# First raw-Bass version of the fused audio tower: deformable tokenizer, attention and mixture-of-experts on five hand-synchronised engines, with rolled unit loops

A Trainium2 kernel in raw Bass, reviewed for correctness before it was run.

## The reference

~~~python
import numpy as np
import jax
import jax.numpy as jnp
def _softmax(x, axis=-1):
    return jax.nn.softmax(x, axis=axis)
def _gelu(x):
    return jax.nn.gelu(x, approximate=True)
def _silu(x):
    return jax.nn.silu(x)
def _sigmoid(x):
    return jax.nn.sigmoid(x)
def _layernorm(x, axis=-1, eps=1e-05):
    m = jnp.mean(x, axis=axis, keepdims=True)
    v = jnp.var(x, axis=axis, keepdims=True)
    return (x - m) / jnp.sqrt(v + eps)
def _scatter_add(tgt, idx, src, axis=0):
    return tgt.at[idx].add(src)
def _segment_sum(src, seg, n):
    return jax.ops.segment_sum(src, seg, n)
kernel_name = 'mk_audio_tower_d1_tok_audfeat512_r4_ddf76b'
def setup_inputs(seed: int=0):
    np.random.seed(seed)
    _w = jnp.asarray
    def _rec_inputs():
        import jax
        import jax.numpy as jnp
        _rk = jax.random.key(seed)
        x = -0.00042137 + 0.99996 * jax.random.normal(jax.random.fold_in(_rk, 1), (128, 750, 64), jnp.float32)
        return x
    x = _rec_inputs()
    def _L0_tok_setup():
        import jax, jax.numpy as jnp
        import numpy as np
        import math
        B, L, C_IN = (64, 792, 64)
        D_MODEL, K = (128, 16)
        W = L // K
        def _positional(S, d, dtype):
            pos = jnp.arange(S, dtype=jnp.float32)[:, None]
            div = jnp.exp(jnp.arange(0, d, 2, dtype=jnp.float32) * (-math.log(10000.0) / d))
            pe = jnp.zeros((S, d), jnp.float32)
            pe = pe.at[:, 0::2].set(jnp.sin(pos * div))
            pe = pe.at[:, 1::2].set(jnp.cos(pos * div))
            return pe.astype(dtype)
        def _gather_cols(xt, idx, L_):
            b, c = (xt.shape[0], xt.shape[1])
            valid = (idx >= 0) & (idx < L_)
            idxc = jnp.clip(idx, 0, L_ - 1).reshape(b, 1, -1)
            g = jnp.take_along_axis(xt, jnp.broadcast_to(idxc, (b, c, idxc.shape[-1])), axis=2)
            g = g.reshape(b, c, idx.shape[1], idx.shape[2])
            return jnp.where(valid[:, None], g, 0.0)
        key = jax.random.key(seed)
        ks = jax.random.split(key, 6)
        fan_in = C_IN * K
        std = math.sqrt(2.0 / (1 + 0.01 ** 2) / fan_in)
        return {'x': jax.random.normal(ks[0], (B, L, C_IN), jnp.float32), 'w_off': jax.random.normal(ks[1], (2 * K, C_IN, K), jnp.float32) * std, 'b_off': jax.random.normal(ks[2], (2 * K,), jnp.float32) * 0.02, 'w_def': jax.random.normal(ks[3], (D_MODEL, C_IN, K), jnp.float32) * std, 'b_def': jax.random.normal(ks[4], (D_MODEL,), jnp.float32) * 0.02, 'cls_token': jax.random.normal(ks[5], (1, 1, D_MODEL), jnp.float32)}
    _L0_tok_all = _L0_tok_setup()
    _L0_tok_in = {k: v for k, v in _L0_tok_all.items() if k in ('w_off', 'b_off', 'w_def', 'b_def', 'cls_token')}
    del _L0_tok_all
    def _L0_attn_setup():
        import jax, jax.numpy as jnp
        import numpy as np
        B, S, E, H = (4, 256, 128, 16)
        key = jax.random.key(seed)
        ks = jax.random.split(key, 6)
        return {'x': jax.random.normal(ks[0], (B, S, E), dtype=jnp.float32), 'Wq': jax.random.normal(ks[1], (E, E), dtype=jnp.float32) * E ** (-0.5), 'Wk': jax.random.normal(ks[2], (E, E), dtype=jnp.float32) * E ** (-0.5), 'Wv': jax.random.normal(ks[3], (E, E), dtype=jnp.float32) * E ** (-0.5), 'W1': jax.random.normal(ks[4], (H, 2 * E), dtype=jnp.float32) * (2 * E) ** (-0.5), 'b1': jnp.zeros((H,), dtype=jnp.float32), 'W2': jax.random.normal(ks[5], (1, H), dtype=jnp.float32) * H ** (-0.5), 'b2': jnp.zeros((1,), dtype=jnp.float32)}
    _L0_attn_all = _L0_attn_setup()
    _L0_attn_in = {k: v for k, v in _L0_attn_all.items() if k in ('Wq', 'Wk', 'Wv', 'W1', 'b1', 'W2', 'b2')}
    del _L0_attn_all
    def _L0_ffn_setup():
        import jax, jax.numpy as jnp
        import numpy as np
        B, S, H, E, K, DF, SH = (8, 1024, 128, 8, 2, 128, 128)
        key = jax.random.key(seed)
        ks = jax.random.split(key, 10)
        n = lambda i, shape, sc: jax.random.normal(ks[i], shape, jnp.float32) * sc
        return {'hidden_states': n(0, (B, S, H), 1.0), 'gate_w': n(1, (E, H), 0.05), 'w1': n(2, (E, H, DF), 0.05), 'b1': n(3, (E, DF), 0.01), 'w2': n(4, (E, DF, H), 0.05), 'b2': n(5, (E, H), 0.01), 'sw1': n(6, (H, SH), 0.05), 'sb1': n(7, (SH,), 0.01), 'sw2': n(8, (SH, H), 0.05), 'sb2': n(9, (H,), 0.01)}
    _L0_ffn_all = _L0_ffn_setup()
    _L0_ffn_in = {k: v for k, v in _L0_ffn_all.items() if k in ('gate_w', 'w1', 'b1', 'w2', 'b2', 'sw1', 'sb1', 'sw2', 'sb2')}
    del _L0_ffn_all
    return {'x': x, 'L0_tok_w_off': _L0_tok_in['w_off'], 'L0_tok_b_off': _L0_tok_in['b_off'], 'L0_tok_w_def': _L0_tok_in['w_def'], 'L0_tok_b_def': _L0_tok_in['b_def'], 'L0_tok_cls_token': _L0_tok_in['cls_token'], 'L0_attn_Wq': _L0_attn_in['Wq'], 'L0_attn_Wk': _L0_attn_in['Wk'], 'L0_attn_Wv': _L0_attn_in['Wv'], 'L0_attn_W1': _L0_attn_in['W1'], 'L0_attn_b1': _L0_attn_in['b1'], 'L0_attn_W2': _L0_attn_in['W2'], 'L0_attn_b2': _L0_attn_in['b2'], 'L0_ffn_gate_w': _L0_ffn_in['gate_w'], 'L0_ffn_w1': _L0_ffn_in['w1'], 'L0_ffn_b1': _L0_ffn_in['b1'], 'L0_ffn_w2': _L0_ffn_in['w2'], 'L0_ffn_b2': _L0_ffn_in['b2'], 'L0_ffn_sw1': _L0_ffn_in['sw1'], 'L0_ffn_sb1': _L0_ffn_in['sb1'], 'L0_ffn_sw2': _L0_ffn_in['sw2'], 'L0_ffn_sb2': _L0_ffn_in['sb2']}
def reference(x, L0_tok_w_off, L0_tok_b_off, L0_tok_w_def, L0_tok_b_def, L0_tok_cls_token, L0_attn_Wq, L0_attn_Wk, L0_attn_Wv, L0_attn_W1, L0_attn_b1, L0_attn_W2, L0_attn_b2, L0_ffn_gate_w, L0_ffn_w1, L0_ffn_b1, L0_ffn_w2, L0_ffn_b2, L0_ffn_sw1, L0_ffn_sb1, L0_ffn_sw2, L0_ffn_sb2):
    import jax
    import jax.numpy as jnp
    def _L0_tok_ref(x, w_off, b_off, w_def, b_def, cls_token):
        import jax, jax.numpy as jnp
        import numpy as np
        import math
        B, L, C_IN = (64, 792, 64)
        D_MODEL, K = (128, 16)
        W = L // K
        def _positional(S, d, dtype):
            pos = jnp.arange(S, dtype=jnp.float32)[:, None]
            div = jnp.exp(jnp.arange(0, d, 2, dtype=jnp.float32) * (-math.log(10000.0) / d))
            pe = jnp.zeros((S, d), jnp.float32)
            pe = pe.at[:, 0::2].set(jnp.sin(pos * div))
            pe = pe.at[:, 1::2].set(jnp.cos(pos * div))
            return pe.astype(dtype)
        def _gather_cols(xt, idx, L_):
            b, c = (xt.shape[0], xt.shape[1])
            valid = (idx >= 0) & (idx < L_)
            idxc = jnp.clip(idx, 0, L_ - 1).reshape(b, 1, -1)
            g = jnp.take_along_axis(xt, jnp.broadcast_to(idxc, (b, c, idxc.shape[-1])), axis=2)
            g = g.reshape(b, c, idx.shape[1], idx.shape[2])
            return jnp.where(valid[:, None], g, 0.0)
        b, l, c = x.shape
        w = l // K
        xr = x[:, :w * K, :].reshape(b, w, K, c)
        off = jnp.einsum('bwkc,ock->bow', xr, w_off) + b_off[None, :, None]
        dy = off[:, 0::2]
        dx = off[:, 1::2]
        base = (jnp.arange(w)[None, :] * K + jnp.arange(K)[:, None]).astype(x.dtype)
        px = base[None] + dx
        x0 = jnp.floor(px)
        frac = px - x0
        x0i = x0.astype(jnp.int32)
        xt = x.transpose(0, 2, 1)
        v0 = _gather_cols(xt, x0i, l)
        v1 = _gather_cols(xt, x0i + 1, l)
        wy = jnp.maximum(0.0, 1.0 - jnp.abs(dy))
        val = wy[:, None] * ((1.0 - frac)[:, None] * v0 + frac[:, None] * v1)
        out = jnp.einsum('bckw,dck->bwd', val, w_def) + b_def
        tok = jnp.concatenate([jnp.broadcast_to(cls_token, (b, 1, D_MODEL)), out], axis=1)
        pe = _positional(w + 1, D_MODEL, tok.dtype)
        return tok + pe[None]
    def _L0_attn_ref(x, Wq, Wk, Wv, W1, b1, W2, b2):
        import jax, jax.numpy as jnp
        import numpy as np
        B, S, E, H = (4, 256, 128, 16)
        embed_dim = x.shape[-1]
        Q = jnp.einsum('bse,oe->bso', x, Wq)
        K = jnp.einsum('bse,oe->bso', x, Wk)
        V = jnp.einsum('bse,oe->bso', x, Wv)
        scores = jnp.einsum('bqe,bke->bqk', Q, K) / jnp.sqrt(jnp.float32(embed_dim))
        W1q, W1k = (W1[:, :embed_dim], W1[:, embed_dim:])
        hq = jnp.einsum('bqe,he->bqh', Q, W1q)
        hk = jnp.einsum('bke,he->bkh', K, W1k)
        hid = jnp.tanh(hq[:, :, None, :] + hk[:, None, :, :] + b1)
        est = jnp.einsum('bqkh,h->bqk', hid, W2[0]) + b2[0]
        attn = jax.nn.softmax(scores + est, axis=-1)
        return jnp.einsum('bqk,bke->bqe', attn, V)
    def _L0_ffn_ref(hidden_states, gate_w, w1, b1, w2, b2, sw1, sb1, sw2, sb2):
        import jax, jax.numpy as jnp
        import numpy as np
        B, S, H, E, K, DF, SH = (8, 1024, 128, 8, 2, 128, 128)
        x = hidden_states
        xf = x.reshape(-1, x.shape[-1])
        T = xf.shape[0]
        scores = jax.nn.softmax(xf @ gate_w.T, axis=-1)
        topk_w, topk_i = jax.lax.top_k(scores, K)
        topk_w = topk_w / (topk_w.sum(-1, keepdims=True) + 1e-20)
        combine = jnp.zeros((T, E), xf.dtype).at[jnp.arange(T)[:, None], topk_i].add(topk_w)
        h1 = jax.nn.relu(jnp.einsum('th,ehf->tef', xf, w1) + b1)
        eo = jnp.einsum('tef,efh->teh', h1, w2) + b2
        y = jnp.einsum('te,teh->th', combine, eo)
        shared = jax.nn.relu(xf @ sw1 + sb1) @ sw2 + sb2
        return (y + shared).reshape(x.shape)
    h = _L0_tok_ref(x, L0_tok_w_off, L0_tok_b_off, L0_tok_w_def, L0_tok_b_def, L0_tok_cls_token)
    h = h + _L0_attn_ref(_layernorm(h, axis=-1), L0_attn_Wq, L0_attn_Wk, L0_attn_Wv, L0_attn_W1, L0_attn_b1, L0_attn_W2, L0_attn_b2)
    h = h + _L0_ffn_ref(_layernorm(h, axis=-1), L0_ffn_gate_w, L0_ffn_w1, L0_ffn_b1, L0_ffn_w2, L0_ffn_b2, L0_ffn_sw1, L0_ffn_sb1, L0_ffn_sw2, L0_ffn_sb2)
    return h
_drawn_inputs = setup_inputs
def setup_inputs(seed=0):
    import zlib
    import numpy as np
    out = dict(_drawn_inputs(seed))
    spreads = {'L0_attn_b1': (0.0, 0.8)}
    factors = {'L0_ffn_b1': 21.913, 'L0_ffn_b2': 8.0, 'L0_ffn_sb1': 8.0, 'L0_ffn_sb2': 5.523}
    for name, (base, spread) in spreads.items():
        noise = np.random.default_rng([zlib.crc32(name.encode()), seed]).standard_normal(out[name].shape)
        drawn = base * np.exp(spread * noise) if base else spread * noise
        out[name] = jnp.asarray(drawn.astype(out[name].dtype))
    for name, factor in factors.items():
        out[name] = (out[name] * factor).astype(out[name].dtype)
    return out
~~~

## The kernel

A first version; none has passed the check yet.

The kernel runs the whole tower on one core in 16 units of 8 batches. Each unit goes from offset prediction and gathered two-tap interpolation through additive-plus-dot attention to a top-2 expert layer. Activations stay feature-major in SBUF, the eight PSUM banks are assigned by hand, and every engine has its own stream with explicit semaphores. The tokenizer front end works two units ahead of the main body. `steps` writes the first pair of units out, rolls the middle in `Fori`, and peels the last pairs where look-ahead must stop.

~~~python
import concourse.bass as bass
from concourse import mybir
from contextlib import ExitStack
B, L, C = 128, 750, 64
K = 16
W = L // K
D = 128
S = W + 1
NB = 8
UNITS = B // NB
WT = [16, 16, 14]
W0 = [0, 16, 32]
NT = [NB * w for w in WT]
T0 = [0, 128, 256]
TOK = NB * W
COLS = NB * S
KP = K // 2
H = 16
E = 8
RT = 94
RN = COLS // RT
QG = 12
EPS = 1e-5
ROUND = 8388608.0
CONSTS = [
    ("ident", [128, 128]), ("wof", [128, KP * 32]), ("stk", [128, 32]), ("boff", [128, 32]),
    ("base", [128, 3 * K]), ("rowbase", [128, 3]), ("wdef", [128, KP * D]), ("bdef", [128, 1]), ("cls", [128, 1]),
    ("peT", [128, S]), ("center", [128, 128]), ("wq", [128, 128]), ("wk", [128, 128]), ("wvT", [128, 128]),
    ("w1qT", [128, H]), ("w1kT", [128, H]), ("b1h", [128, 1]), ("gwT", [128, E]), ("tri", [128, E * E]),
    ("w1e", [128, 9 * 128]), ("w2e", [128, 9 * 128]), ("fb1", [128, 9]), ("sel", [24, E * 128]), ("b2col", [128, 1]),
]
ROWS = [("w2col", [H, 1]), ("b2e", [9, 128])]
def wait(eng, sem, n):
    if isinstance(n, int) and n <= 0:
        return
    eng.wait_ge(sem, n)
class Chain:
    def __init__(self, eng, sem):
        self.eng, self.sem, self.base, self.n = eng, sem, 0, 0
    def __call__(self, ins):
        ins.then_inc(self.sem, 1)
        self.n += 1
        self.eng.wait_ge(self.sem, self.base + self.n)
    def mark(self):
        self.at = self.n
    def loop(self, i, first, per):
        self.outer = self.base + self.n
        self.base, self.n = self.outer + (i - first) * per, 0
    def end(self, trips, per):
        assert self.n == per, (self.n, per)
        self.base, self.n = self.outer + trips * per, 0
def audio_tower(nc, x, consts, rows, out):
    fp32, bf16, i32 = mybir.dt.float32, mybir.dt.bfloat16, mybir.dt.int32
    ALU, ACT, AX = mybir.AluOpType, mybir.ActivationFunctionType, mybir.AxisListType
    turned = nc.dram_tensor("turned", (NB, S * S), fp32, kind="Internal").ap()
    ctx = ExitStack()
    with ctx:
        def sb(name, shape, dt=fp32):
            return ctx.enter_context(nc.sbuf_tensor(name, shape, dt))
        def sem(name):
            return ctx.enter_context(nc.semaphore(name))
        cs = {name: sb("c_" + name, shape) for name, shape in CONSTS}
        ident, center = cs["ident"], cs["center"]
        wof = cs["wof"][:, :].rearrange("p (k o) -> p k o", o=32)
        wdef = cs["wdef"][:, :].rearrange("p (k d) -> p k d", d=D)
        w1e = cs["w1e"][:, :].rearrange("p (e f) -> p e f", f=128)
        w2e = cs["w2e"][:, :].rearrange("p (e f) -> p e f", f=128)
        base = cs["base"][:, :].rearrange("p (j k) -> p j k", k=K)
        identb = sb("identb", [128, 128], bf16)
        selb = sb("selb", [24, E, 128], bf16)
        ones = sb("ones", [128, 128])
        mean1 = sb("mean1", [128, 1])
        scoreB = sb("scoreB", [128, 128])
        w1pad = sb("w1pad", [128, 2, 2, 32])
        w2blk = sb("w2blk", [128, NB])
        b2pad = sb("b2pad", [128, 128])
        pe_b = sb("pe_b", [128, S])
        cls_pe = sb("cls_pe", [128, 1])
        xt = [sb(f"xt{p}", [128, 3, K * C]) for p in range(2)]
        XT = sb("XT", [128, KP, TOK])
        off4 = sb("off4", [128, TOK])
        offs = sb("offs", [128, 3, 32])
        px = sb("px", [128, 3, K])
        nwy = sb("nwy", [128, 3, K])
        rr = sb("rr", [128, 3, K])
        e01 = sb("e01", [128, 3, K, 2])
        e01f = e01[:, :, :, :].rearrange("p j k s -> p (j k s)")
        rowb = sb("rowb", [128, 3])
        idx = [sb(f"idx{p}", [128, 3 * K], i32) for p in range(2)]
        aw = [sb(f"aw{p}", [128, 3, K, 2]) for p in range(2)]
        G = [sb(f"G{p}", [128, 3, K, 2 * C]) for p in range(2)]
        VAL = sb("VAL", [128, 3, K * C])
        VT = sb("VT", [128, KP, TOK])
        h0 = sb("h0", [128, NB, S])
        SQ = sb("SQ", [128, COLS])
        HC = sb("HC", [128, COLS])
        Z = sb("Z", [128, NB, S])
        Zf = Z[:, :, :].rearrange("p b s -> p (b s)")
        var = sb("var", [RT, RN])
        nt_ = sb("nt_", [RT, RN])
        ry = sb("ry", [RT, RN])
        ishift = sb("ishift", [RT, RN], i32)
        diag = sb("diag", [RT, RN, RT])
        Y = sb("Y", [128, NB, S])
        V = sb("V", [128, NB, 128])
        hq = sb("hq", [128, S])
        hk = sb("hk", [128, S])
        TH = sb("TH", [128, S, S])
        est = sb("est", [128, 2, QG // 2 * S])
        estq = sb("estq", [S, NB, S])
        SC = sb("SC", [S, NB, S])
        smx = sb("smx", [S, NB])
        ssum = sb("ssum", [S, NB])
        sinv = sb("sinv", [S, NB])
        PR = sb("PR", [S, NB, S])
        PT = sb("PT", [128, COLS])
        h1 = sb("h1", [128, COLS])
        lg = sb("lg", [RT, RN, E])
        gmx = sb("gmx", [RT, RN])
        gp = sb("gp", [RT, RN, E])
        gsum = sb("gsum", [RT, RN])
        ginv = sb("ginv", [RT, RN])
        gt = sb("gt", [RT, RN, E, E])
        eq = sb("eq", [RT, RN, E, E])
        rank = sb("rank", [RT, RN, E])
        c9 = sb("c9", [RT, RN, 9])
        c3 = sb("c3", [RT, RN, 3, E], bf16)
        cres = sb("cres", [RT, RN, E])
        cT3 = sb("cT3", [24, COLS], bf16)
        cT9 = sb("cT9", [128, COLS])
        HE = [sb(f"HE{i}", [128, COLS]) for i in range(2)]
        GE = [sb(f"GE{i}", [128, COLS]) for i in range(2)]
        h2 = sb("h2", [128, COLS])
        OUTS = [sb(f"OUTS{p}", [RT, RN, 128]) for p in range(2)]
        bank = [ctx.enter_context(nc.psum_tensor(f"bank{i}", [128, 512], fp32)) for i in range(8)]
        bank2b = bank[2][:, :].bitcast(bf16)
        def cols(t):
            return bank[t][:, 0:COLS]
        const_in, zeroed, psum_zeroed, setup_psum, setup_mats, dve_consts = (
            sem(n) for n in ("const_in", "zeroed", "psum_zeroed", "setup_psum", "setup_mats", "dve_consts"))
        blk_in = sem("blk_in")
        NCONST = 16 * len(CONSTS)
        x_in = [[sem(f"x_in{p}{j}") for j in range(3)] for p in range(2)]
        gathered = [[sem(f"gathered{p}{j}") for j in range(3)] for p in range(2)]
        out_done = [sem(f"out_done{p}") for p in range(2)]
        est_out, est_moved = sem("est_out"), sem("est_moved")
        tp_full = sem("tp_full")
        xt_ready, vt_ready = sem("xt_ready"), sem("vt_ready")
        off4_full, off4_ready, ot_full, ot_read, idx_ready = (
            sem(n) for n in ("off4_full", "off4_ready", "ot_full", "ot_read", "idx_ready"))
        val_ready, tok_full, h0_ready = (sem(n) for n in ("val_ready", "tok_full", "h0_ready"))
        hc_full, sq_ready, hc_ready, var_full, diag_ready, rstd_full, z_ready = (
            sem(n) for n in ("hc_full", "sq_ready", "hc_ready", "var_full", "diag_ready", "rstd_full", "z_ready"))
        hqk_full, y_full, y_ready, v_full, v_ready, add_ready, th_ready = (
            sem(n) for n in ("hqk_full", "y_full", "y_ready", "v_full", "v_ready", "add_ready", "th_ready"))
        s_full, est_full, est_ready, sc_ready, exp_ready, p_ready, pt_full, pt_ready, av_full, h1_ready = (
            sem(n) for n in ("s_full", "est_full", "est_ready", "sc_ready", "exp_ready", "p_ready", "pt_full",
                             "pt_ready", "av_full", "h1_ready"))
        gl_full, lg_ready, gexp_ready, c_ready, ct_full, ct_ready = (
            sem(n) for n in ("gl_full", "lg_ready", "gexp_ready", "c_ready", "ct_full", "ct_ready"))
        up_full, he_ready, cb_full, ge_ready, down_done, yacc_full, h2_ready, out_full, outs_ready = (
            sem(n) for n in ("up_full", "he_ready", "cb_full", "ge_ready", "down_done", "yacc_full", "h2_ready",
                             "out_full", "outs_ready"))
        dve_chain, act_chain = sem("dve_chain"), sem("act_chain")
        def groups_x(m, h):
            return 6 * h if isinstance(m, int) and m == 0 else 12 * (2 * m + h) - 6
        def groups_v(u):
            if isinstance(u, int) and u == UNITS - 1:
                return 12 * u + 6
            return 12 * u + 12
        block = ctx.enter_context(nc.Block())
        def steps(eng, step, chain=None, last=UNITS):
            if chain:
                chain.mark()
            for h in range(2):
                step(0, h)
            per = chain.n - chain.at if chain else 0
            trips = last // 2 - 1
            with eng.Fori(1, last // 2) as i:
                if chain:
                    chain.loop(i, 1, per)
                for h in range(2):
                    step(i, h)
            if chain:
                chain.end(trips, per)
            for m in range(last // 2, UNITS // 2):
                for h in range(2):
                    step(m, h)
        @block.sync
        def _(sp):
            def load_x(m, h):
                u = 2 * m + h
                for j in range(3):
                    if not (isinstance(m, int) and m == 0):
                        sp.wait_ge(tp_full, groups_x(m - 1, h) + 2 * (j + 1))
                    src = x[bass.ds(NB * u, NB), W0[j] * K * C:(W0[j] + WT[j]) * K * C]
                    sp.dma_start(xt[h][0:NT[j], j, :],
                                 src.rearrange("b (w n) -> w b n", w=WT[j])).then_inc(x_in[h][j], 16)
            def step(m, h):
                u = 2 * m + h
                m3, h3 = m + 1 + (h + 1) // 2, (h + 1) % 2
                if not (isinstance(m, int) and 2 * m3 + h3 >= UNITS):
                    load_x(m3, h3)
                sp.wait_ge(est_ready, 2 * (u + 1))
                for g in range(4):
                    n = min(QG, S - QG * g)
                    src = est[32 * g:32 * g + NB, :, :].rearrange("b s n -> b (s n)")[:, 0:n * S]
                    sp.dma_start(turned[:, QG * S * g:QG * S * g + n * S], src).then_inc(est_out, 16)
                sp.wait_ge(est_out, 64 * (u + 1))
                sp.dma_start(estq[:, :, :], turned.rearrange("b (q k) -> q b k", k=S)).then_inc(est_moved, 16)
                sp.wait_ge(outs_ready, u + 1)
                sp.dma_start(out[bass.ds(COLS * u, COLS), :].rearrange("(t r) d -> r t d", r=RT),
                             OUTS[h][:, :, :]).then_inc(out_done[h], 16)
            load_x(0, 0)
            load_x(0, 1)
            load_x(1, 0)
            steps(sp, step, last=UNITS - 4)
            for h in range(2):
                sp.wait_ge(out_done[h], 16 * UNITS // 2)
        @block.gpsimd
        def _(pool):
            pool.memset(w2blk[:, :], 0.0).then_inc(zeroed, 1)
            pool.memset(b2pad[:, :], 0.0).then_inc(zeroed, 1)
            pool.memset(w1pad[:, :, :, :], 0.0).then_inc(zeroed, 1)
            pool.memset(PT[:, :], 0.0).then_inc(zeroed, 1)
            pool.memset(V[:, :, :], 0.0).then_inc(zeroed, 1)
            pool.memset(cT9[:, :], 0.0).then_inc(zeroed, 1)
            pool.memset(c9[:, :, :], 1.0).then_inc(zeroed, 1)
            pool.memset(ones[:, :], 1.0).then_inc(zeroed, 1)
            pool.memset(mean1[:, :], 1.0 / D).then_inc(zeroed, 1)
            def gathers(m, h):
                u = 2 * m + h
                pool.wait_ge(idx_ready, u + 1)
                for j in range(3):
                    if not (isinstance(m, int) and m == 0):
                        pool.wait_ge(val_ready, 3 * u - 5 + j)
                    for k in range(K):
                        col = j * K + k
                        pool.indirect_dma_start(
                            out=G[h][0:NT[j], j, k, :], out_offset=None, in_=x.rearrange("b (l c) -> (b l) c", c=C),
                            in_offset=bass.IndirectOffsetOnAxis(ap=idx[h][0:NT[j], col:col + 1], axis=0),
                        ).then_inc(gathered[h][j], 16)
            steps(pool, gathers)
        @block.scalar
        def _(act):
            chain = Chain(act, act_chain)
            for name, _s in CONSTS:
                act.dma_start(cs[name][:, :], consts[name]).then_inc(const_in, 16)
            act.wait_ge(zeroed, 2)
            for b in range(NB):
                act.dma_start(w2blk[H * b:H * b + H, b:b + 1], rows["w2col"]).then_inc(blk_in, 16)
            act.dma_start(b2pad[0:9, :], rows["b2e"]).then_inc(blk_in, 16)
            def evacuate(first, n, dst, nrow, ready):
                act.wait_ge(tp_full, first + n + 1)
                act.activation(dst, bank[n % 2][:, 0:4 * nrow].rearrange("p (k t) -> p k t", k=4), ACT.Copy).then_inc(ready, 1)
            def stage_a(m, h):
                u = 2 * m + h
                first = groups_x(m, h)
                wait(act, off4_full, u)
                for j in range(3):
                    for half in range(2):
                        evacuate(first, 2 * j + half,
                                 XT[:, 4 * half:4 * half + 4, T0[j]:T0[j] + NT[j]], NT[j], xt_ready)
                wait(act, ot_full, u)
                act.wait_ge(off4_full, u + 1)
                act.activation(off4[:, :], bank[2][:, 0:TOK], ACT.Copy).then_inc(off4_ready, 1)
            def layer_norm(n, b, ready=None):
                act.wait_ge(hc_full, n + 1)
                act.activation(SQ[:, :], cols(b), ACT.Square).then_inc(sq_ready, 1)
                act.activation(HC[:, :], cols(b), ACT.Copy).then_inc(hc_ready, 1)
            def step(m, h):
                u = 2 * m + h
                wait(act, tok_full, u)
                for j in range(3):
                    for half in range(2):
                        evacuate(groups_v(u), 2 * j + half,
                                 VT[:, 4 * half:4 * half + 4, T0[j]:T0[j] + NT[j]], NT[j], vt_ready)
                if not (isinstance(m, int) and m + 1 >= UNITS // 2):
                    stage_a(m + 1, h)
                layer_norm(2 * u, 5)
                act.wait_ge(y_full, u + 1)
                act.activation(Y[:, :, :].rearrange("p b s -> p (b s)"), cols(7), ACT.Copy).then_inc(y_ready, 1)
                for half in range(2):
                    act.wait_ge(add_ready, 2 * u + half + 1)
                    q0, q1 = (0, 2 * QG) if half == 0 else (2 * QG, S)
                    act.activation(TH[:, q0:q1, :], TH[:, q0:q1, :], ACT.Tanh).then_inc(th_ready, 1)
                act.wait_ge(v_full, u + 1)
                for half in range(2):
                    act.activation(V[0:S, 4 * half:4 * half + 4, :],
                                   bank[2 + half][0:S, :].rearrange("p (b n) -> p b n", b=4), ACT.Copy).then_inc(v_ready, 1)
                act.wait_ge(sc_ready, u + 1)
                act.activation(SC[:, :, :], SC[:, :, :], ACT.Exp).then_inc(exp_ready, 1)
                act.wait_ge(pt_full, u + 1)
                act.activation(PT[0:S, :], bank[6][0:S, 0:COLS], ACT.Copy).then_inc(pt_ready, 1)
                layer_norm(2 * u + 1, 7)
                act.wait_ge(lg_ready, u + 1)
                act.activation(lg[:, :, :], lg[:, :, :], ACT.Exp).then_inc(gexp_ready, 1)
                def hidden(e):
                    act.wait_ge(up_full, 9 * u + e + 1)
                    if e >= 2:
                        act.wait_ge(ge_ready, 8 * u + e - 1)
                    act.activation(HE[e % 2][:, :], cols(5 + e % 2), ACT.Relu, bias=cs["fb1"][:, e:e + 1]).then_inc(he_ready, 1)
                hidden(0)
                hidden(1)
                act.wait_ge(ct_full, 2 * u + 1)
                act.activation(cT3[:, :], bank2b[0:24, 0:COLS], ACT.Copy).then_inc(ct_ready, 1)
                act.wait_ge(ct_full, 2 * u + 2)
                act.activation(cT9[0:9, :], bank[3][0:9, 0:COLS], ACT.Copy).then_inc(ct_ready, 1)
                for e in range(2, 9):
                    hidden(e)
                act.wait_ge(out_full, u + 1)
                if not (isinstance(m, int) and m == 0):
                    act.wait_ge(out_done[h], 16 * m)
                act.activation(OUTS[h][:, :, :], bank[4][0:RT, :].rearrange("p (t n) -> p t n", t=RN),
                               ACT.Copy).then_inc(outs_ready, 1)
            act.wait_ge(psum_zeroed, 8)
            stage_a(0, 0)
            stage_a(0, 1)
            act.wait_ge(setup_psum, 3)
            act.activation(scoreB[:, :], bank[5][:, 0:128], ACT.Copy, scale=float(D) ** -0.5).then_inc(setup_mats, 1)
            act.wait_ge(zeroed, 9)
            for qk in range(2):
                for par in range(2):
                    act.activation(w1pad[:, qk, par, H * par:H * par + H], bank[6 + qk][:, 0:H], ACT.Copy).then_inc(setup_mats, 1)
            steps(act, step)
        @block.vector
        def _(dve):
            chain = Chain(dve, dve_chain)
            for b in range(8):
                dve.memset(bank[b][:, :], 0.0).then_inc(psum_zeroed, 1)
            dve.memset(est[:, :, :], 0.0).then_inc(dve_consts, 1)
            dve.wait_ge(const_in, NCONST)
            dve.tensor_copy(identb[:, :], ident[:, :]).then_inc(dve_consts, 1)
            dve.tensor_copy(selb[:, :, :].rearrange("p e n -> p (e n)"), cs["sel"][:, :]).then_inc(dve_consts, 1)
            dve.tensor_copy(rowb[:, :], cs["rowbase"][:, :]).then_inc(dve_consts, 1)
            dve.tensor_scalar(pe_b[:, :], cs["peT"][:, :], cs["bdef"][:, 0:1], None, ALU.add).then_inc(dve_consts, 1)
            dve.tensor_tensor(cls_pe[:, :], cs["cls"][:, :], cs["peT"][:, 0:1], ALU.add).then_inc(dve_consts, 1)
            dve.wait_ge(dve_consts, 6)
            chain(dve.tensor_copy(h0[:, :, 0:1], cls_pe[:, :].unsqueeze(1).broadcast_to([128, NB, 1])))
            dve.wait_ge(psum_zeroed, 8)
            def stage_a(m, h):
                u = 2 * m + h
                dve.wait_ge(ot_full, u + 1)
                dve.tensor_tensor(offs[:, :, :], bank[3][:, 0:96].rearrange("p (j o) -> p j o", o=32),
                                  cs["boff"][:, :].unsqueeze(1).broadcast_to([128, 3, 32]), ALU.add).then_inc(ot_read, 1)
                dve.wait_ge(ot_read, u + 1)
                chain(dve.tensor_tensor(px[:, :, :], offs[:, :, K:2 * K], base, ALU.add))
                chain(dve.scalar_tensor_tensor(nwy[:, :, :], offs[:, :, 0:K], -1.0, offs[:, :, 0:K], ALU.mult, ALU.max))
                chain(dve.tensor_scalar(rr[:, :, :], px[:, :, :], -0.5, 0.0, ALU.add, ALU.max))
                chain(dve.tensor_scalar(nwy[:, :, :], nwy[:, :, :], 1.0, 1.0, ALU.min, ALU.subtract))
                chain(dve.tensor_scalar(rr[:, :, :], rr[:, :, :], float(L - 2), ROUND, ALU.min, ALU.add))
                chain(dve.tensor_scalar(rr[:, :, :], rr[:, :, :], ROUND, None, ALU.subtract))
                chain(dve.tensor_tensor(idx[h][:, :].rearrange("p (j k) -> p j k", k=K), rr[:, :, :],
                                        rowb[:, :].unsqueeze(2).broadcast_to([128, 3, K]), ALU.add))
                chain(dve.tensor_tensor(e01[:, :, :, 0], px[:, :, :], rr[:, :, :], ALU.subtract))
                chain(dve.tensor_scalar(e01[:, :, :, 1], e01[:, :, :, 0], 1.0, None, ALU.subtract))
                chain(dve.scalar_tensor_tensor(e01f, e01f, -1.0, e01f, ALU.mult, ALU.max))
                chain(dve.tensor_scalar(e01f, e01f, 1.0, 1.0, ALU.min, ALU.subtract))
                chain(dve.tensor_scalar(rowb[:, :], rowb[:, :], float(NB * L), None, ALU.add))
                dve.tensor_tensor(aw[h][:, :, :, :], e01[:, :, :, :], nwy[:, :, :].unsqueeze(3).broadcast_to([128, 3, K, 2]),
                                  ALU.mult).then_inc(idx_ready, 1)
            def layer_norm(n, b):
                dve.wait_ge(var_full, n + 1)
                chain(dve.tensor_scalar(var[:, :], bank[6][0:RT, COLS:COLS + RN], EPS, None, ALU.add))
                chain(dve.tensor_scalar(ishift[:, :], var[:, :].bitcast(i32), 1, None, ALU.logical_shift_right))
                chain(dve.tensor_scalar(ry[:, :].bitcast(i32), ishift[:, :], -1.0, float(0x5F3759DF), ALU.mult, ALU.add))
                for _i in range(3):
                    chain(dve.scalar_tensor_tensor(nt_[:, :], ry[:, :], -0.5, ry[:, :], ALU.mult, ALU.mult))
                    chain(dve.tensor_tensor(nt_[:, :], nt_[:, :], var[:, :], ALU.mult))
                    chain(dve.scalar_tensor_tensor(ry[:, :], nt_[:, :], 1.5, ry[:, :], ALU.add, ALU.mult))
                dve.tensor_tensor(diag[:, :, :], ident[0:RT, 0:RT].unsqueeze(1).broadcast_to([RT, RN, RT]),
                                  ry[:, :].unsqueeze(2).broadcast_to([RT, RN, RT]), ALU.mult).then_inc(diag_ready, 1)
                dve.wait_ge(rstd_full, n + 1)
                dve.wait_ge(hc_ready, n + 1)
                dve.tensor_tensor(Zf, HC[:, :], cols(6), ALU.mult).then_inc(z_ready, 1)
            def step(m, h):
                u = 2 * m + h
                for j in range(3):
                    dve.wait_ge(gathered[h][j], 16 * K * (m + 1))
                    g = G[h][0:NT[j], j, :, :].rearrange("p k (s c) -> p (k s) c", s=2)
                    w = aw[h][0:NT[j], j, :, :].rearrange("p k s -> p (k s)").unsqueeze(2).broadcast_to([NT[j], 2 * K, C])
                    chain(dve.tensor_tensor(g, g, w, ALU.mult))
                    if not (isinstance(m, int) and u == 0):
                        dve.wait_ge(tp_full, groups_v(u - 1) + 2 * (j + 1))
                    g = G[h][0:NT[j], j, :, :]
                    dve.tensor_tensor(VAL[0:NT[j], j, :].rearrange("p (k c) -> p k c", c=C), g[:, :, 0:C],
                                      g[:, :, C:2 * C], ALU.add).then_inc(val_ready, 1)
                dve.wait_ge(tok_full, u + 1)
                for j in range(3):
                    s0 = 1 + W0[j]
                    ins = dve.tensor_tensor(
                        h0[:, :, s0:s0 + WT[j]].rearrange("p b s -> p s b"),
                        bank[4][:, T0[j]:T0[j] + NT[j]].rearrange("p (w b) -> p w b", b=NB),
                        pe_b[:, s0:s0 + WT[j]].unsqueeze(2).broadcast_to([128, WT[j], NB]), ALU.add)
                ins.then_inc(h0_ready, 1)
                if not (isinstance(m, int) and m + 1 >= UNITS // 2):
                    stage_a(m + 1, h)
                layer_norm(2 * u, 5)
                dve.wait_ge(hqk_full, u + 1)
                chain(dve.tensor_scalar(hq[:, :], bank[5][:, 0:S], cs["b1h"][:, 0:1], None, ALU.add))
                chain(dve.tensor_copy(hk[:, :], bank[5][:, S:2 * S]))
                for half in range(2):
                    q0, q1 = (0, 2 * QG) if half == 0 else (2 * QG, S)
                    dve.tensor_tensor(TH[:, q0:q1, :], hq[:, q0:q1].unsqueeze(2).broadcast_to([128, q1 - q0, S]),
                                      hk[:, :].unsqueeze(1).broadcast_to([128, q1 - q0, S]), ALU.add).then_inc(add_ready, 1)
                dve.wait_ge(est_full, u + 1)
                for s in range(2):
                    dve.tensor_scalar(est[:, s, :], bank[(5, 7)[s]][:, 0:QG // 2 * S], cs["b2col"][:, 0:1], None,
                                      ALU.add).then_inc(est_ready, 1)
                dve.wait_ge(est_moved, 16 * (u + 1))
                dve.wait_ge(s_full, u + 1)
                chain(dve.tensor_tensor(SC[:, :, :], bank[4][0:S, 0:COLS].rearrange("p (b s) -> p b s", b=NB),
                                        estq[:, :, :], ALU.add))
                chain(dve.reduce_max(smx[:, :], SC[:, :, :], AX.X))
                dve.tensor_tensor(SC[:, :, :], SC[:, :, :], smx[:, :].unsqueeze(2).broadcast_to([S, NB, S]),
                                  ALU.subtract).then_inc(sc_ready, 1)
                dve.wait_ge(exp_ready, u + 1)
                chain(dve.reduce_sum(ssum[:, :], SC[:, :, :], AX.X))
                chain(dve.reciprocal(sinv[:, :], ssum[:, :]))
                dve.tensor_tensor(PR[:, :, :], SC[:, :, :], sinv[:, :].unsqueeze(2).broadcast_to([S, NB, S]),
                                  ALU.mult).then_inc(p_ready, 1)
                dve.wait_ge(av_full, u + 1)
                dve.tensor_tensor(h1[:, :], cols(5), h0[:, :, :].rearrange("p b s -> p (b s)"), ALU.add).then_inc(h1_ready, 1)
                layer_norm(2 * u + 1, 7)
                dve.wait_ge(gl_full, u + 1)
                glv = bank[4][0:RT, 0:RN * E].rearrange("p (t e) -> p t e", e=E)
                chain(dve.reduce_max(gmx[:, :], glv, AX.X))
                dve.tensor_tensor(lg[:, :, :], glv, gmx[:, :].unsqueeze(2).broadcast_to([RT, RN, E]),
                                  ALU.subtract).then_inc(lg_ready, 1)
                dve.wait_ge(gexp_ready, u + 1)
                chain(dve.reduce_sum(gsum[:, :], lg[:, :, :], AX.X))
                chain(dve.reciprocal(ginv[:, :], gsum[:, :]))
                chain(dve.tensor_tensor(gp[:, :, :], lg[:, :, :], ginv[:, :].unsqueeze(2).broadcast_to([RT, RN, E]), ALU.mult))
                other = gp[:, :, :].unsqueeze(2).broadcast_to([RT, RN, E, E])
                own = gp[:, :, :].unsqueeze(3).broadcast_to([RT, RN, E, E])
                chain(dve.tensor_tensor(eq[:, :, :, :], other, own, ALU.is_equal))
                chain(dve.tensor_tensor(eq[:, :, :, :].rearrange("p t i j -> p t (i j)"),
                                        eq[:, :, :, :].rearrange("p t i j -> p t (i j)"),
                                        cs["tri"][0:RT, :].unsqueeze(1).broadcast_to([RT, RN, E * E]), ALU.mult))
                chain(dve.tensor_tensor(gt[:, :, :, :], other, own, ALU.is_gt))
                chain(dve.tensor_tensor(gt[:, :, :, :], gt[:, :, :, :], eq[:, :, :, :], ALU.add))
                chain(dve.reduce_sum(rank[:, :, :], gt[:, :, :, :], AX.X))
                chain(dve.scalar_tensor_tensor(gp[:, :, :], rank[:, :, :], 2.0, gp[:, :, :], ALU.is_lt, ALU.mult))
                chain(dve.reduce_sum(gsum[:, :], gp[:, :, :], AX.X))
                chain(dve.tensor_scalar(gsum[:, :], gsum[:, :], 1e-20, None, ALU.add))
                chain(dve.reciprocal(ginv[:, :], gsum[:, :]))
                chain(dve.tensor_tensor(c9[:, :, 0:E], gp[:, :, :], ginv[:, :].unsqueeze(2).broadcast_to([RT, RN, E]), ALU.mult))
                chain(dve.tensor_copy(c3[:, :, 0, :], c9[:, :, 0:E]))
                chain(dve.tensor_tensor(cres[:, :, :], c9[:, :, 0:E], c3[:, :, 0, :], ALU.subtract))
                chain(dve.tensor_copy(c3[:, :, 1, :], cres[:, :, :]))
                dve.tensor_tensor(c3[:, :, 2, :], cres[:, :, :], c3[:, :, 1, :], ALU.subtract).then_inc(c_ready, 1)
                for e in range(E):
                    dve.wait_ge(cb_full, 8 * u + e + 1)
                    dve.wait_ge(he_ready, 9 * u + e + 1)
                    if e >= 2:
                        dve.wait_ge(down_done, 9 * u + e - 1)
                    dve.tensor_tensor(GE[e % 2][:, :], HE[e % 2][:, :], cols(2 + e % 2), ALU.mult).then_inc(ge_ready, 1)
                dve.wait_ge(yacc_full, u + 1)
                dve.tensor_tensor(h2[:, :], cols(7), h1[:, :], ALU.add).then_inc(h2_ready, 1)
            stage_a(0, 0)
            stage_a(0, 1)
            dve.wait_ge(zeroed, 9)
            steps(dve, step, chain, last=UNITS - 2)
        @block.tensor
        def _(pe):
            def stage_a(m, h):
                u = 2 * m + h
                for j in range(3):
                    pe.wait_ge(x_in[h][j], 16 * (m + 1))
                    for half in range(2):
                        n = 2 * j + half
                        ring_wait("x", u, n)
                        turn(n, [xt[h][0:NT[j], j, 128 * k:128 * k + 128] for k in range(4 * half, 4 * half + 4)], NT[j])
                pe.wait_ge(xt_ready, 6 * (u + 1))
                wait(pe, ge_ready, 8 * (u - 2) if not (isinstance(m, int) and m == 0) else 0)
                for r in range(2):
                    for g in range(4):
                        kp = 4 * r + g
                        mm = pe.matmul(bank[2][32 * g:32 * g + 32, 0:TOK], wof[:, kp, :], XT[:, kp, :],
                                       start=(r == 0), stop=(r == 1), skip_group_check=True)
                mm.then_inc(off4_full, 1)
                pe.wait_ge(off4_ready, u + 1)
                wait(pe, ot_read, u)
                for j in range(3):
                    mm = pe.matmul(bank[3][0:NT[j], 32 * j:32 * j + 32], off4[:, T0[j]:T0[j] + NT[j]], cs["stk"][:, :],
                                   start=True, stop=True)
                mm.then_inc(ot_full, 1)
            def ring_wait(kind, u, k):
                if kind == "x":
                    if k >= 2:
                        pe.wait_ge(xt_ready, 6 * u + k - 1)
                    elif isinstance(u, int) and u < 2:
                        wait(pe, xt_ready, 6 * u + k - 1)
                    else:
                        pe.wait_ge(vt_ready, 6 * (u - 2) + 5 + k)
                else:
                    if k >= 2:
                        pe.wait_ge(vt_ready, 6 * u + k - 1)
                    elif isinstance(u, int) and u >= UNITS - 1:
                        wait(pe, vt_ready, 6 * u + k - 1)
                    else:
                        pe.wait_ge(xt_ready, 6 * (u + 2) + k - 1)
            def turn(n, srcs, nrow):
                for i, src in enumerate(srcs):
                    mm = pe.transpose(bank[n % 2][:, i * nrow:(i + 1) * nrow], src, ident[0:nrow, 0:nrow])
                mm.then_inc(tp_full, 1)
            def layer_norm(n, src, b):
                pe.matmul(cols(b), center[:, :], src, start=True, stop=True).then_inc(hc_full, 1)
                pe.wait_ge(sq_ready, n + 1)
                for t in range(RN):
                    mm = pe.matmul(bank[6][0:RT, COLS + t:COLS + t + 1], SQ[:, RT * t:RT * t + RT], mean1[:, :],
                                   start=True, stop=True)
                mm.then_inc(var_full, 1)
                pe.wait_ge(diag_ready, n + 1)
                pe.matmul(cols(6), ones[0:RT, :], diag[:, :, :].rearrange("p t r -> p (t r)"),
                          start=True, stop=True).then_inc(rstd_full, 1)
                pe.wait_ge(z_ready, n + 1)
            def step(m, h):
                u = 2 * m + h
                for j in range(3):
                    pe.wait_ge(val_ready, 3 * u + j + 1)
                    for half in range(2):
                        n = 2 * j + half
                        ring_wait("v", u, n)
                        turn(n, [VAL[0:NT[j], j, 128 * k:128 * k + 128] for k in range(4 * half, 4 * half + 4)], NT[j])
                pe.wait_ge(vt_ready, 6 * (u + 1))
                wait(pe, outs_ready, u)
                for kp in range(KP):
                    mm = pe.matmul(bank[4][:, 0:TOK], wdef[:, kp, :], VT[:, kp, :], start=(kp == 0), stop=(kp == KP - 1))
                mm.then_inc(tok_full, 1)
                if not (isinstance(m, int) and m + 1 >= UNITS // 2):
                    stage_a(m + 1, h)
                pe.wait_ge(h0_ready, u + 1)
                layer_norm(2 * u, h0[:, :, :].rearrange("p b s -> p (b s)"), 5)
                for qk in range(2):
                    for par in range(2):
                        for g in range(4):
                            mm = pe.matmul(bank[5][32 * g:32 * g + 32, qk * S:qk * S + S], w1pad[:, qk, par, :],
                                           Z[:, 2 * g + par, :], start=(par == 0), stop=(par == 1), skip_group_check=True)
                mm.then_inc(hqk_full, 1)
                pe.matmul(cols(7), scoreB[:, :], Zf, start=True, stop=True).then_inc(y_full, 1)
                for b in range(NB):
                    mm = pe.matmul(bank[2 + b // 4][0:S, 128 * (b % 4):128 * (b % 4) + 128], Z[:, b, :], cs["wvT"][:, :],
                                   start=True, stop=True)
                mm.then_inc(v_full, 1)
                pe.wait_ge(y_ready, u + 1)
                for b in range(NB):
                    mm = pe.matmul(bank[4][0:S, S * b:S * b + S], Y[:, b, :], Z[:, b, :], start=True, stop=True)
                mm.then_inc(s_full, 1)
                for g in range(4):
                    pe.wait_ge(th_ready, 2 * u + g // 2 + 1)
                    for s in range(2):
                        q0 = QG * g + QG // 2 * s
                        q1 = min(q0 + QG // 2, S)
                        mm = pe.matmul(bank[(5, 7)[s]][32 * g:32 * g + NB, 0:(q1 - q0) * S], w2blk[:, :],
                                       TH[:, q0:q1, :].rearrange("p q k -> p (q k)"), start=True, stop=True)
                mm.then_inc(est_full, 1)
                pe.wait_ge(p_ready, u + 1)
                for b in range(NB):
                    mm = pe.transpose(bank[6][0:S, S * b:S * b + S], PR[:, b, :], ident[0:S, 0:S])
                mm.then_inc(pt_full, 1)
                pe.wait_ge(pt_ready, u + 1)
                pe.wait_ge(v_ready, 2 * (u + 1))
                for b in range(NB):
                    mm = pe.matmul(bank[5][:, S * b:S * b + S], V[:, b, :], PT[:, S * b:S * b + S], start=True, stop=True)
                mm.then_inc(av_full, 1)
                pe.wait_ge(h1_ready, u + 1)
                layer_norm(2 * u + 1, h1[:, :], 7)
                for t in range(RN):
                    mm = pe.matmul(bank[4][0:RT, E * t:E * t + E], Zf[:, RT * t:RT * t + RT], cs["gwT"][:, :], start=True, stop=True)
                mm.then_inc(gl_full, 1)
                def up(e):
                    if e >= 2:
                        pe.wait_ge(he_ready, 9 * u + e - 1)
                    pe.matmul(cols(5 + e % 2), w1e[:, e, :], Zf, start=True, stop=True).then_inc(up_full, 1)
                def weights_of(e):
                    if e >= 2:
                        pe.wait_ge(ge_ready, 8 * u + e - 1)
                    pe.matmul(cols(2 + e % 2), selb[:, e, :], cT3[:, :], start=True, stop=True).then_inc(cb_full, 1)
                def down(e):
                    if e < E:
                        pe.wait_ge(ge_ready, 8 * u + e + 1)
                    else:
                        pe.wait_ge(he_ready, 9 * u + e + 1)
                    pe.matmul(cols(7), w2e[:, e, :], GE[e % 2][:, :] if e < E else HE[e % 2][:, :],
                              start=(e == 0), stop=False).then_inc(down_done, 1)
                up(0)
                up(1)
                pe.wait_ge(c_ready, u + 1)
                for t in range(RN):
                    mm = pe.transpose(bank2b[0:24, RT * t:RT * t + RT], c3[:, t, :, :].rearrange("p a e -> p (a e)"),
                                      identb[0:RT, 0:RT])
                mm.then_inc(ct_full, 1)
                for t in range(RN):
                    mm = pe.transpose(bank[3][0:9, RT * t:RT * t + RT], c9[:, t, :], ident[0:RT, 0:RT])
                mm.then_inc(ct_full, 1)
                pe.wait_ge(ct_ready, 2 * (u + 1))
                weights_of(0)
                weights_of(1)
                for e in range(9):
                    down(e)
                    if e + 2 < 9:
                        up(e + 2)
                    if e + 2 < E:
                        weights_of(e + 2)
                pe.matmul(cols(7), b2pad[:, :], cT9[:, :], start=False, stop=True).then_inc(yacc_full, 1)
                pe.wait_ge(h2_ready, u + 1)
                for t in range(RN):
                    mm = pe.transpose(bank[4][0:RT, 128 * t:128 * t + 128], h2[:, RT * t:RT * t + RT], ident[:, :])
                mm.then_inc(out_full, 1)
            pe.wait_ge(const_in, NCONST)
            pe.wait_ge(psum_zeroed, 8)
            pe.wait_ge(zeroed, 9)
            stage_a(0, 0)
            stage_a(0, 1)
            pe.wait_ge(blk_in, 16 * (NB + 1))
            pe.wait_ge(dve_consts, 6)
            pe.matmul(bank[5][:, 0:128], cs["wq"][:, :], cs["wk"][:, :], start=True, stop=True).then_inc(setup_psum, 1)
            pe.matmul(bank[6][:, 0:H], cs["wq"][:, :], cs["w1qT"][:, :], start=True, stop=True).then_inc(setup_psum, 1)
            pe.matmul(bank[7][:, 0:H], cs["wk"][:, :], cs["w1kT"][:, :], start=True, stop=True).then_inc(setup_psum, 1)
            pe.wait_ge(setup_mats, 5)
            steps(pe, step)
def kernel(**inputs):
    import numpy as np
    import concourse.bacc as bacc
    from concourse.bass_utils import run_bass_kernel_spmd
    f = np.float32
    a = {n: np.asarray(v) for n, v in inputs.items()}
    p = np.arange(128)
    def taps(w):
        o = w.shape[0]
        return w.transpose(2, 1, 0).reshape(KP, 2, C, o).transpose(1, 2, 0, 3).reshape(128, KP * o)
    pos = np.arange(S, dtype=f)[:, None]
    div = np.exp(np.arange(0, D, 2, dtype=f) * f(-np.log(10000.0) / D))
    pe = np.zeros((S, D), f)
    pe[:, 0::2] = np.sin(pos * div)
    pe[:, 1::2] = np.cos(pos * div)
    base = np.stack([(W0[j] + p // NB)[:, None] * K + np.arange(K)[None, :] for j in range(3)], 1).astype(f)
    sel = np.zeros((24, E, 128), f)
    for r in range(24):
        sel[r, r % E] = 1
    dydx = np.r_[np.arange(0, 32, 2), np.arange(1, 32, 2)]
    boff = a["L0_tok_b_off"][dydx]
    W1 = a["L0_attn_W1"]
    host = {
        "ident": np.eye(128, dtype=f), "wof": taps(a["L0_tok_w_off"][dydx]), "stk": np.tile(np.eye(32, dtype=f), (4, 1)),
        "boff": np.broadcast_to(boff, (128, 32)), "base": base.reshape(128, 48),
        "rowbase": np.repeat((p % NB * L)[:, None], 3, 1).astype(f), "wdef": taps(a["L0_tok_w_def"]),
        "bdef": a["L0_tok_b_def"][:, None], "cls": a["L0_tok_cls_token"].reshape(128, 1), "peT": pe.T,
        "center": (np.eye(128) - 1.0 / D).astype(f), "wq": a["L0_attn_Wq"], "wk": a["L0_attn_Wk"], "wvT": a["L0_attn_Wv"].T,
        "w1qT": W1[:, :D].T, "w1kT": W1[:, D:].T, "b1h": np.tile(a["L0_attn_b1"], NB)[:, None],
        "gwT": a["L0_ffn_gate_w"].T, "tri": np.broadcast_to(np.tril(np.ones((E, E), f), -1).reshape(1, 64), (128, 64)),
        "w1e": np.concatenate([a["L0_ffn_w1"], a["L0_ffn_sw1"][None]]).transpose(1, 0, 2).reshape(128, 9 * 128),
        "w2e": np.concatenate([a["L0_ffn_w2"], a["L0_ffn_sw2"][None]]).transpose(1, 0, 2).reshape(128, 9 * 128),
        "fb1": np.concatenate([a["L0_ffn_b1"], a["L0_ffn_sb1"][None]]).T, "sel": sel.reshape(24, E * 128),
        "b2col": np.broadcast_to(a["L0_attn_b2"], (128, 1)),
        "w2col": a["L0_attn_W2"].T, "b2e": np.concatenate([a["L0_ffn_b2"], a["L0_ffn_sb2"][None]]),
        "x": a["x"].reshape(B, L * C),
    }
    nc = bacc.Bacc("TRN2", target_bir_lowering=False, num_devices=1)
    arrays, aps = {}, {}
    for name, v in host.items():
        v = np.ascontiguousarray(v)
        arrays[f"in_{name}"] = v
        aps[name] = nc.dram_tensor(f"in_{name}", v.shape, mybir.dt.from_np(v.dtype), kind="ExternalInput").ap()
    out = nc.dram_tensor("out_0", (B * S, D), mybir.dt.float32, kind="ExternalOutput").ap()
    audio_tower(nc, aps["x"], aps, aps, out)
    r = run_bass_kernel_spmd(nc, [arrays], core_ids=[0])
    return r.results[0]["out_0"].reshape(B, S, D)
~~~

## The check

The check is the build for the chip, then a run in the instruction-level simulator with its race detector on. The run must end, and the outputs must be finite and agree with the reference within bounds. The ways it can end:

A. it passes
B. a data race: two accesses to the same memory (SBUF, PSUM or DRAM) that nothing orders, a PSUM bank conflict among them
C. a semaphore race: a wait that different increments can meet, or an increment or clear that is not ordered with a wait and can change what the wait sees
D. deadlock or hang: instructions wait on each other for ever, whether the build finds the cycle, the simulator stops, or the run times out
E. NaN or inf turns up in an output or on the way
F. wrong values: finite, but they differ from the reference by more than the check allows
G. a read of memory that was never written or still holds another tile's data, or an access out of bounds
H. the build refuses the kernel: no space, an operand or instruction that the hardware rules do not allow, or a check of the builder such as low-precision accumulation
I. the chip stops the program with an error

## The review, before the run

**Loop trips and look-ahead (most at risk).** `steps` emits pair 0 in Python, then `Fori(1, last // 2)`, then peels `range(last // 2, UNITS // 2)` with integer `m`. In the steps of PE, ACT and DVE, look-ahead is suppressed only by `if not (isinstance(m, int) and m + 1 >= UNITS // 2)`, which needs an integer `m`.
- SP uses `last=UNITS - 4`, so pairs 6 and 7 are peeled. Its loads end at unit 15.
- DVE uses `last=UNITS - 2`, so pair 7 is peeled and its `stage_a` is skipped.
- Pool uses the default, which is harmless because `gathers` has no look-ahead.
- PE and ACT call `steps(pe, step)` and `steps(act, step)` with `last=UNITS`. Their loop covers i = 1..7 and nothing is peeled.

At i = 7 the index is a register, so both engines run `stage_a(8, h)` for units 16 and 17, which do not exist.

Numbers for PE at (7, 0):
- It transposes V for unit 14, issues the token matmul, then reaches `pe.wait_ge(x_in[h][j], 16 * (m + 1))`, which is 144 on `x_in[0][0]`.
- SP loads even units 0..14 into that buffer, 8 loads of 16, so the semaphore stops at 128.

The other engines then stop too:
- ACT in `stage_a(8, 0)` has `first` = 12·16−6 = 186 and waits for `tp_full` ≥ 187. PE stopped at 186.
- DVE skips `stage_a` and waits for `var_full` ≥ 29, which holds 28.
- SP waits for `est_ready` ≥ 30, which holds 28.

No remaining instruction can raise any of these. The integer-only branches for unit 15 in `groups_v` and `ring_wait` are likewise unreachable from PE and ACT.

**Transpose ring, banks 0 and 1.** The order is X0, X1, V0, X2, V1, and so on. `groups_x` = 12u−6 and `groups_v` = 12u+12 match it, and each `ring_wait` asks for the evacuation two groups back. Safe through V14.

**Banks 2 to 7.**
- Bank 2 offsets wait for `ge_ready` 8(u−2), so the previous unit's expert weights have been read. Bank 3 adds `ot_read`.
- Bank 4 waits for `outs_ready`, then `h0_ready`, then `p_ready`.
- Banks 5, 6 and 7 are handed over through `z_ready`, `y_ready`, `th_ready`, `p_ready` and `he_ready`.
- No two engines meet in a bank. The PSUM page of the Trainium skill makes that an error.
- The four `g` groups in bank 5 (`hq`, then `hk`) use separate quadrants, and in each quadrant the `hq` pair closes before the `hk` start.

**SBUF reuse.**
- `xt` is guarded by `tp_full`, `G` by `val_ready` 3u−5+j, and `VAL` by `groups_v(u-1)`.
- `idx` and `aw` are rewritten only after all 256(m+1) of `gathered`.
- `OUTS` is guarded by `out_done` 16m.
- `est`, `turned` and `estq` are ordered by `est_out` 64(u+1) and `est_moved`.

**Counts.** `Chain` issues equal numbers per pair in the prologue and the loop, so the assertion holds. `setup_mats` reaches 5, `blk_in` reaches 144 and `zeroed` reaches 9. DMA waits ask for full totals, so partial completions cannot satisfy them.

**Space.** SBUF comes to about 185 KiB per partition, under the roughly 208 KiB the SBUF page gives as usable. PSUM uses exactly 8 banks, and there are about 75 semaphores.

**Uninitialised reads.** All banks are memset first. The padding rows of `V`, `PT`, `cT9` and `b2pad` and the padding columns of `w1pad` are zeroed. Partitions 112–127 of tile 2 are finite and unused.

**Numerics and layout.**
- The two-tap weights with the clamp at L−2 reproduce the reference's zeroing at both ends. The largest gather ends exactly at the end of `x`.
- The magic-constant rsqrt with three Newton steps is adequate.
- The rank by `is_gt` plus the `tri` tie-break matches top-k. The three-way bf16 split keeps the combine weights near fp32.

**Builder doubts.** The `x` load pairs a 2-D destination [128, 1024] with a 3-D source [16, 8, 1024]. The gather takes 128 elements from 64-wide rows. Both rely on the builder matching element counts rather than shapes.

**Least trusted place:** the default `last=UNITS` used by PE and ACT, whose steps look one pair ahead.

Chances: A 2, B 3, C 2, D 82, E 1, F 2, G 2, H 5, I 1.

Forecast: D

## The result

The version deadlocked.

~~~text
DeadlockException: Deadlock detected!
simulate(): machine quiescent with 18 timeline(s) still parked — deadlock:
  core 0 I-1156: parked on SemWait { wait: SyncWait { sync_type: semaphore, id: 123, ant_name: Some("tp_full"), wait_mode: sem_ge_reg, wait_value: None, wait_reg: Some("Activation_tmp_1153") }, receive_overhead_ns: 8 }
  core 0 I-1158: parked on DeviceAcquire { device: Engine { engine: Activation, component: WAIT_STAGE }, role: OTHER, parts: DeviceParts { mask: 65535, mode: 0 } }
  core 0 I-232: parked on SemWait { wait: SyncWait { sync_type: semaphore, id: 150, ant_name: Some("est_ready"), wait_mode: sem_ge_imm, wait_value: Some(30), wait_reg: None }, receive_overhead_ns: 0 }
  core 0 I-2711: parked on SemWait { wait: SyncWait { sync_type: semaphore, id: 137, ant_name: Some("var_full"), wait_mode: sem_ge_imm, wait_value: Some(29), wait_reg: None }, receive_overhead_ns: 7 }
  core 0 I-2713: parked on DeviceAcquire { device: Engine { engine: DVE, component: WAIT_STAGE }, role: OTHER, parts: DeviceParts { mask: 65535, mode: 0 } }
  core 0 I-2715: parked on DeviceAcquire { device: Engine { engine: DVE, component: WAIT_STAGE }, role: OTHER, parts: DeviceParts { mask: 65535, mode: 0 } }
  core 0 I-2717: parked on DeviceAcquire { device: Engine { engine: DVE, component: WAIT_STAGE }, role: OTHER, parts: DeviceParts { mask: 65535, mode: 0 } }
  core 0 I-2719: parked on DeviceAcquire { device: Engine { engine: DVE, component: WAIT_STAGE }, role: OTHER, parts: DeviceParts { mask: 65535, mode: 0 } }
  core 0 I-2721: parked on DeviceAcquire { device: Engine { engine: DVE, component: WAIT_STAGE }, role: OTHER, parts: DeviceParts { mask: 65535, mode: 0 } }
  core 0 I-2723: parked on DeviceAcquire { device: Engine { engine: DVE, component: WAIT_STAGE }, role: OTHER, parts: DeviceParts { mask: 65535, mode: 0 } }
  core 0 I-2725: parked on DeviceAcquire { device: Engine { engine: DVE, component: WAIT_STAGE }, role: OTHER, parts: DeviceParts { mask: 65535, mode: 0 } }
  core 0 I-2727: parked on DeviceAcquire { device: Engine { engine: DVE, component: WAIT_STAGE }, role: OTHER, parts: DeviceParts { mask: 65535, mode: 0 } }
  core 0 I-2735: parked on DeviceAcquire { device: Engine { engine: DVE, component: ISSUE_QUEUE }, role: OTHER, parts: DeviceParts { mask: 65535, mode: 0 } }
  core 0 I-4324: parked on SemWait { wait: SyncWait { sync_type: semaphore, id: 96, ant_name: Some("barrier_Pool_Activation_PE_DVE_SP_gather"), wait_mode: sem_ge_imm, wait_value: Some(4), wait_reg: None }, receive_ove
~~~

## The repair

A later version passed the same check. Against the failing version:

~~~diff
--- before.py
+++ after.py
@@ -161,6 +161,7 @@
         up_full, he_ready, cb_full, ge_ready, down_done, yacc_full, h2_ready, out_full, outs_ready = (
             sem(n) for n in ("up_full", "he_ready", "cb_full", "ge_ready", "down_done", "yacc_full", "h2_ready",
                              "out_full", "outs_ready"))
+        passed = sem("passed")
         dve_chain, act_chain = sem("dve_chain"), sem("act_chain")
         def groups_x(m, h):
             return 6 * h if isinstance(m, int) and m == 0 else 12 * (2 * m + h) - 6
@@ -234,6 +235,7 @@
                 for j in range(3):
                     if not (isinstance(m, int) and m == 0):
                         pool.wait_ge(val_ready, 3 * u - 5 + j)
+                    pool.sem_inc(passed, 1)
                     for k in range(K):
                         col = j * K + k
                         pool.indirect_dma_start(
@@ -322,7 +324,7 @@
             for qk in range(2):
                 for par in range(2):
                     act.activation(w1pad[:, qk, par, H * par:H * par + H], bank[6 + qk][:, 0:H], ACT.Copy).then_inc(setup_mats, 1)
-            steps(act, step)
+            steps(act, step, last=UNITS - 2)
         @block.vector
         def _(dve):
             chain = Chain(dve, dve_chain)
@@ -556,6 +558,7 @@
                                        TH[:, q0:q1, :].rearrange("p q k -> p (q k)"), start=True, stop=True)
                 mm.then_inc(est_full, 1)
                 pe.wait_ge(p_ready, u + 1)
+                pe.sem_inc(passed, 1)
                 for b in range(NB):
                     mm = pe.transpose(bank[6][0:S, S * b:S * b + S], PR[:, b, :], ident[0:S, 0:S])
                 mm.then_inc(pt_full, 1)
@@ -619,7 +622,7 @@
             pe.matmul(bank[6][:, 0:H], cs["wq"][:, :], cs["w1qT"][:, :], start=True, stop=True).then_inc(setup_psum, 1)
             pe.matmul(bank[7][:, 0:H], cs["wk"][:, :], cs["w1kT"][:, :], start=True, stop=True).then_inc(setup_psum, 1)
             pe.wait_ge(setup_mats, 5)
-            steps(pe, step)
+            steps(pe, step, last=UNITS - 2)
 def kernel(**inputs):
     import numpy as np
     import concourse.bacc as bacc
~~~

## Which parts matter

Each of these was run through the same check:

- the repair without its part at lines 237 to 237 (from `for k in range(K):`) of the failing version: passed the check
- the repair without its part at lines 559 to 559 (from `for b in range(NB):`) of the failing version: passed the check
- only the part of the repair at lines 164 to 164 (from `dve_chain, act_chain = sem("dve_chain"), sem("act_chain")`) of the failing version: deadlocked, as before
- only the part of the repair at lines 325 to 325 (from `steps(act, step)`) of the failing version: deadlocked, as before
- only the part of the repair at lines 622 to 622 (from `steps(pe, step)`) of the failing version: deadlocked, as before
- the repair without its part at lines 325 to 325 (from `steps(act, step)`) of the failing version: deadlocked, as before

## Why

**The fault.** `steps` has the default `last=UNITS`, and PE and ACT call it that way: `steps(pe, step)` and `steps(act, step)`. The loop `with eng.Fori(1, last // 2) as i:` then runs i = 1..7, and `range(last // 2, UNITS // 2)` is empty. Both steps look one pair ahead, and the only stop is `if not (isinstance(m, int) and m + 1 >= UNITS // 2):`. With a loop register the `isinstance` test is false, so the look-ahead is emitted for trip i = 7 as well. That trip runs `stage_a(8, 0)`, unit 16 of a 16-unit problem.

**Order of events, trip 7, h = 0 (u = 14).**
- PE transposes V14 and issues the token matmul. `tp_full` is then 96 (X0..X15) + 90 (V0..V14) = 186. Next comes `pe.wait_ge(x_in[h][j], 16 * (m + 1))`, that is 144 on `x_in[0][0]`. SP loads eight even units, so the semaphore ends at 128 and no line raises it again.
- ACT evacuates V14 up to 186 and enters `stage_a(8, 0)`. Its wait on `off4_full` ≥ 16 is met. Then `first` = 12·16−6 = 186, and it waits for `tp_full` ≥ 187. This is the `tp_full` line, with `sem_ge_reg`, as expected inside a rolled loop.
- DVE has pair 7 peeled and skips `stage_a`. In `layer_norm(28, 5)` it waits for `var_full` ≥ 29. PE raises that only in its own `layer_norm`, which stands after `stage_a` in `step`. The tool prints 29 as an immediate.
- SP waits for `est_ready` ≥ 30. DVE raises that later in `step` than its `layer_norm`. The tool prints 30.

The root is therefore not a cycle but a wait whose producer does not exist, with the other engines stopped behind it.

**The repair.** `steps(act, step, last=UNITS - 2)` and `steps(pe, step, last=UNITS - 2)` end the loops at i = 6 and peel pair 7 with an integer `m`, as DVE already did. The guard then works, and the integer branches for unit 15 come into use. `groups_v(15)` becomes 186 where the general form gives 192, and `ring_wait` asks for `vt_ready` 89 and 90 in place of `xt_ready` 101 and 102, which no real unit supplies. This is a cure: the repaired kernel passes the whole check, values included.

Both lines are needed:
- With only line 325 (ACT) repaired, the run still deadlocked. By the code, PE still waits for 144.
- With only line 622 (PE) repaired, and with the whole repair less line 325, the run still deadlocked. By the code, PE now reaches `pe.wait_ge(sq_ready, n + 1)` for 29. ACT supplies that in its `layer_norm`, after the `stage_a(8, 0)` in which it waits for `tp_full` ≥ 187. The 187th group is the first of V15, which PE issues only in the next step.

**Lines with no part in it.** No line waits on `passed`. Leaving out its increment at line 237, or the one at line 559, still passed, and its declaration alone still deadlocked. The two `steps` lines without any `passed` line: not run.

**Not settled.** The printed list ends before all 18 timelines, and no PE line is visible, so PE's stop at 144 comes from the code. The messages of the part runs are not printed. The `barrier_Pool_Activation_PE_DVE_SP_gather` line names no engine. Pool is a likely owner, since the last waits in its stream (`idx_ready` 16, `val_ready` 40 to 42) are already met.

## On a chip

It would hang there too: PE's wait for 144 has no remaining increment in the code, whatever the timing. The Trainium skill's "Debugging Trainium Hangs" page lists unsatisfiable semaphore waits as a cause of kernel hangs; no chip run is shown.

## The review in hindsight

The review was right in letter and cause. The deciding step was listing `last` for each engine and then noting "At i = 7 the index is a register, so both engines run `stage_a(8, h)` for units 16 and 17". It then set 144 against eight loads of 16.

Its predicted stops agree with the tool: `tp_full` parked on a register wait, `var_full` at 29, `est_ready` at 30. It named both calls, and the part runs show that both had to change.

The two items under "Builder doubts", the load with unequal shapes and the gather of 128 elements from 64-wide rows, were not faults under this check: the repaired version passes with those lines unchanged.

## What to carry to other kernels

When a pipelined loop body looks ahead and its stop condition needs a Python integer, check for each engine that every trip in which the stop must act is peeled out of the rolled loop. Write each engine's trip range beside the range of units its producer supplies, and compare the last wait value with the producer's total. Where several engines share such a look-ahead, check each of them: repairing PE without ACT, or ACT alone, still deadlocked here.
